# A change to a kernel

A Trainium2 kernel in raw Bass. Each change is traced through the code before it is run; then its result is given, and at the end why.

## The inputs

From the reference program:

~~~python
kernel_name = 'mk_seq_postln_d2_jaxref_r4_e9c903'
~~~

The reference program's inputs, by name, type and shape:

~~~text
L0_attn_x: float32 [8, 512, 256]
L0_attn_Wqkv: float32 [256, 768]
L0_attn_Wproj: float32 [256, 256]
L0_attn_bproj: float32 [256]
L0_attn_alpha: float32 [16]
L0_attn_beta: float32 [16]
L0_attn_gamma: float32 [16]
L0_attn_A: float32 [4, 32, 32]
L0_attn_Wphi1: float32 [4, 32, 16]
L0_attn_bphi1: float32 [4, 16]
L0_attn_Wphi2: float32 [4, 16, 4]
L0_attn_bphi2: float32 [4, 4]
L0_attn_Wpsi1: float32 [4, 32, 32]
L0_attn_bpsi1: float32 [4, 32]
L0_attn_ln_g: float32 [4, 32]
L0_attn_ln_b: float32 [4, 32]
L0_attn_Wpsi2: float32 [4, 32, 4]
L0_attn_bpsi2: float32 [4, 4]
L0_attn_mixing: float32 [4]
L0_attn_temp_scale: float32 []
L0_ffn_slot_query: float32 [1, 16, 256]
L0_ffn_d_Wq: float32 [256, 256]
L0_ffn_d_Wk: float32 [256, 256]
L0_ffn_d_Wv: float32 [256, 256]
L0_ffn_d_Wo: float32 [256, 256]
L0_ffn_d_bq: float32 [256]
L0_ffn_d_bk: float32 [256]
L0_ffn_d_bv: float32 [256]
L0_ffn_d_bo: float32 [256]
L0_ffn_c_Wq: float32 [256, 256]
L0_ffn_c_Wk: float32 [256, 256]
L0_ffn_c_Wv: float32 [256, 256]
L0_ffn_c_Wo: float32 [256, 256]
L0_ffn_c_bq: float32 [256]
L0_ffn_c_bk: float32 [256]
L0_ffn_c_bv: float32 [256]
L0_ffn_c_bo: float32 [256]
L0_ffn_e_ln_g: float32 [16, 256]
L0_ffn_e_ln_b: float32 [16, 256]
L0_ffn_e_W1: float32 [16, 256, 1024]
L0_ffn_e_b1: float32 [16, 1024]
L0_ffn_e_Wg: float32 [16, 256, 1024]
L0_ffn_e_bg: float32 [16, 1024]
L0_ffn_e_W2: float32 [16, 1024, 256]
L0_ffn_e_b2: float32 [16, 256]
L1_attn_Wq: float32 [256, 256]
L1_attn_Wk: float32 [256, 256]
L1_attn_Wv: float32 [256, 256]
L1_attn_Wo: float32 [256, 256]
L1_attn_gn_weight: float32 [256]
L1_attn_gn_bias: float32 [256]
L1_ffn_wqkv: float32 [2, 256, 1536]
L1_ffn_q_scale: float32 [2, 64]
L1_ffn_k_scale: float32 [2, 64]
L1_ffn_wo: float32 [2, 512, 256]
L1_ffn_ln_g: float32 [2, 256]
L1_ffn_ln_b: float32 [2, 256]
L1_ffn_w1: float32 [2, 256, 1364]
L1_ffn_b1: float32 [2, 1364]
L1_ffn_w2: float32 [2, 682, 256]
L1_ffn_b2: float32 [2, 256]
~~~

## The kernel

This version passes the check below. Parts that the changes do not touch are left out, as marked.

~~~python
import concourse.bass as bass
from concourse import mybir
from contextlib import ExitStack
F32 = mybir.dt.float32
BF16 = mybir.dt.bfloat16
ACT = mybir.ActivationFunctionType
ALU = mybir.AluOpType
AX = mybir.AxisListType
P = 128
SEQS, TOKENS, CH = 8, 512, 256
TILES = TOKENS // P
CHUNKS = CH // P
EPS = 1e-5
def split(ap, *sizes):
    names = "abcd"[:len(sizes)]
    return ap.rearrange(f"p ({' '.join(names)}) -> p {' '.join(names)}", **dict(zip(names, sizes)))
def spread(ap, shape):
    while len(ap.shape) < len(shape):
        ap = ap.unsqueeze(len(ap.shape))
    return ap.to_broadcast(list(shape))
# ... lines 21 to 25 left out
    def wait_ge(self, sem, value):
        if isinstance(sem, str):
            value += self.continues.get(sem, ("", 0))[1] if value else 0
            sem = self.s[sem]
        if value > self.seen.get(id(sem), 0):
            self.seen[id(sem)] = value
            self.e.wait_ge(sem, value)
class Chain:
    def __init__(self, sem):
        self.sem, self.n = sem, 0
    def up(self):
        self.n += 1
        return self.sem
class Ring:
    def __init__(self, banks, uses, counts):
        self.banks, self.place, self.uses, self.counts = banks, {u: n for n, u in enumerate(uses)}, uses, counts
    def bank(self, use):
        return self.banks[self.place[use] % len(self.banks)]
    def emptied(self, use):
        n = self.place[use] - len(self.banks)
        if n < 0:
            return None
        kind, unit, index = self.uses[n]
        name, per, first, step = self.counts[kind]
        return name, unit * per + index // step + first
class Columns:
    def __init__(self, arena, at, end):
        self.arena, self.at, self.end = arena, at, end
    def take(self, n):
        at = self.at
# ... lines 56 to 58 left out
UNITS, UNIT, HALF, HD1, H1 = 32, 4, 8, 16, 16
# ... lines 60 to 62 left out
def tasks1():
    at = {(u, t): [] for u in range(-LAG, UNITS) for t in range(TILES)}
    at[-1, 2].append(("gate", 0, 1))
    for k in range(2, 9):
        at[k // 2 - 1, 1 + 2 * (k % 2)].append(("gate", 0, k))
    for b in range(SEQS):
        at[b, 3].append(("bias", b, 0))
    for k in range(SEQS):
        if k + 1 < SEQS:
            for h in (0, 1):
                for side in (0, 1):
                    at[4 * k + 2 * h, side].append(("qk", 2 * k + 2 + h, side))
            if k:
                for t, step in enumerate(((4 * k + 1, 0), (4 * k + 1, 2), (4 * k + 1, 3), (4 * k + 3, 1))):
                    at[step].append(("v", k + 1, t))
        if k:
            b = k - 1
            at[4 * k, 0].append(("gather", b, 0))
            at[4 * k + 1, 1].append(("inverse", b, 0))
            at[4 * k + 2, 0].append(("scale", b, 0))
            at[4 * k + 2, 1].append(("scale", b, 1))
            for t, step in enumerate(((4 * k + 2, 3), (4 * k + 3, 0), (4 * k + 3, 2), (4 * k + 3, 3))):
                at[step].append(("proj", b, t))
            at[4 * k + 3, 3].append(("norm", b, 0))
            if k + 1 < SEQS:
# ... lines 88 to 107 stand in the diff
        self.whole = [r.take(2 * TOKENS) for _ in range(2)]
        self.parts = [split(r.take(3 * TOKENS // 2).bitcast(BF16), 3, TOKENS) for _ in range(2)]
        self.rows16 = [r.take(TOKENS // 2).bitcast(BF16) for _ in range(2)]
        values = [r.take(TILES * RUN)]
        self.ex = [split(r.take(UNIT * TOKENS), UNIT, TOKENS) for _ in range(3)]
        values.append(r.take(TILES * RUN))
        self.values = [split(v, TILES, RUN) for v in values]
# ... lines 115 to 123 left out
        self.factor = split(r.take(32), 4, SEQS)
        self.sums = [r.take(4 * TOKENS) for _ in range(2)]
        self.norm1 = [r.take(64) for _ in range(2)]
        here = r.at
        self.few, self.dens = r.take(64), r.take(4 * TOKENS)
        r.at = here
        g = r.take(16 + 9 * P)
        self.wqk = split(r.take(1024), CHUNKS, H1, 2 * HD1)
# ... lines 132 to 136 left out
        once = self.sums[1]
# ... lines 138 to 141 left out
        self.dens_dram = nc.dram_tensor("dens", (SEQS, 2, UNIT, 4 * TOKENS), F32).ap()
        self.at1 = tasks1()
        uses = []
        for u in range(-LAG, UNITS):
            for t in range(TILES):
                if shift_at(u, t):
                    uses.append(("shift", u + 1, 0))
                uses += [x for x in self.at1[u, t] if x[0] in MISC]
# ... lines 150 to 156 stand in the diff
            for t in range(TILES):
                yield u, t
    def bank1(self, use):
        return self.psum[:, (self.misc_early if use in self.misc_early.place else self.misc).bank(use)]
    def exp_bank1(self, k):
        late = (UNITS - LAG) * TILES * UNIT
        return 3 + k % 2 if k < late else (3, 4, 0, 1, 2)[(k - late) % 5]
    def tensor1(self, e, w):
# ... lines 165 to 167 left out
        before = None
        for u, t in self.steps1():
            for j in range(UNIT):
                n = u + LAG
                if n < UNITS:
# ... lines 173 to 175 left out
                    if k >= 3:
                        w.wait_ge("a_m", k - 2)
                    e.matmul(self.psum[:, k % 3], stack[0:STACK, 0, j, t * P:(t + 1) * P], stack[0:STACK, 1, j, :],
                             start=True, stop=True).then_inc(s["a_max"], 1)
                if u >= 0:
# ... lines 181 to 186 left out
                    elif late >= 2:
                        w.wait_ge("a_m", 4 * TILES * UNITS)
# ... lines 189 to 195 left out
            if shift_at(u, t):
                self.tensor1_task(e, w, "shift", u + 1, 0)
# ... lines 198 to 200 left out
        for kind, unit, index in TAIL:
# ... lines 202 to 205 left out
    def tensor1_values(self, e, w, u, t):
        s, b, g, k = self.s, u // 4, u % 4, u * TILES + t
        ex, v, bank = self.ex[k % 3], self.values[b % 2], self.psum[:, 5]
# ... lines 209 to 212 left out
        elif t == 0:
            w.wait_ge("a_out", u)
# ... lines 215 to 218 left out
    def tensor1_task(self, e, w, kind, unit, index):
# ... lines 220 to 222 left out
        if kind not in MISC:
            return
        use = (kind, unit, index)
        bank = self.bank1(use)
        if use in self.misc_early.place:
# ... lines 228 to 232 left out
        elif emptied and emptied[0] == "slot":
# ... lines 234 to 236 left out
        if kind == "qk":
# ... lines 238 to 249 left out
        elif kind == "shift":
# ... lines 251 to 255 left out
        elif kind == "proj":
            sums = self.sums[unit % 2]
            w.wait_ge("a_scale", 2 * unit + 2)
            w.wait_ge("l_wproj", 16)
            for g in range(2):
                at = 2 * g * TOKENS + index * P
                i = e.matmul(bank[:, 0:CH], sums[:, at:at + P], self.w1proj[:, g], start=g == 0, stop=g == 1)
            i.then_inc(s["a_proj"], 1)
        elif kind == "turn0" or kind == "turn1":
            c = 1 if kind == "turn1" else 0
            w.wait_ge("a_norm", unit + 1)
# ... lines 267 to 272 stand in the diff
            flat = lambda ap: ap.rearrange("p h s -> p (h s)")
            w.wait_ge("l_slot", 32)
            if index:
                w.wait_ge("s_blk", 1)
            for c in range(CHUNKS):
                for f in range(CHUNKS):
                    if index == 0:
                        i = e.matmul(bank[:, c * 16:c * 16 + 16], self.slot_w[0][:, f, c * P:(c + 1) * P], split(self.S("slotT"), CHUNKS, 16)[:, f], start=f == 0, stop=f == 1)
# ... lines 281 to 286 left out
        s, bank = self.s, self.psum[:, 5]
# ... lines 288 to 294 left out
    def tensor1_gate(self, e, w, k, bank):
        s, S = self.s, self.S
        ax, hid, phi, psi, dev, sq, rs, pg, psi2 = self.g_area
        qk = ax
        w.wait_ge("a_gated", GATE_IN[k])
        w.wait_ge("l_small", 16)
        if k == 1:
            i = e.matmul(bank[:, 0:P], S("a_phi1")[0:32], qk[0:32], start=True, stop=True)
        elif k == 2:
            i = e.matmul(bank[0:16, 0:P], S("a_phi2"), hid, start=True, stop=True)
        elif k == 3:
            i = e.matmul(bank[:, 0:P], S("a_A")[0:32], qk[0:32], start=True, stop=True)
# ... lines 307 to 314 left out
        elif k == 8:
            terms, place = split(psi2, 4, 4, SEQS), split(S("spread16"), 4, P)
            for j in range(4):
                i = e.matmul(split(bank[:, 0:32], 4, SEQS), place[0:16, j], terms[0:16, :, j, :], start=j == 0, stop=j == 3)
        i.then_inc(s["a_gate"], 1)
    def scalar1(self, e, w):
# ... lines 321 to 323 left out
        for u, t in self.steps1():
# ... lines 325 to 332 left out
            if shift_at(u, t):
# ... lines 334 to 337 left out
                e.activation(self.rows16[n % 2][0:ROWS * UNIT], self.bank1(("shift", n, 0))[0:ROWS * UNIT], ACT.Copy).then_inc(s["a_rows"], 1)
            for task in self.at1[u, t]:
                self.scalar1_task(e, w, *task)
        for kind, unit, index in TAIL:
# ... lines 342 to 345 left out
    def scalar1_task(self, e, w, kind, unit, index):
        s, S, bank = self.s, self.S, self.bank1((kind, unit, index)) if kind in MISC else None
        if kind == "qk":
# ... lines 349 to 352 left out
            elif n >= 2:
                w.wait_ge("a_cutv", n - 1)
            whole = self.whole[n % 2][:, 0:TOKENS]
            if index == 0:
                w.wait_ge("a_setup", 1)
                e.activation(whole, bank, ACT.Copy, scale=self.alpha[:, unit % 2:unit % 2 + 1]).then_inc(s["a_whole"], 1)
            else:
                e.activation(whole, bank, ACT.Copy).then_inc(s["a_whole"], 1)
        elif kind == "v":
# ... lines 362 to 365 left out
            e.activation(split(self.values[unit % 2][:, index, 16:RUN], H1, 32)[:, :, 0:HD1], split(bank[:, 0:CH], H1, HD1), ACT.Copy).then_inc(s["a_vr"], 1)
        elif kind == "turn1":
            w.wait_ge("a_put1", unit + 1)
            e.activation(self.xT[:, unit, 1, 1:], bank, ACT.Copy).then_inc(s["a_xTa"], 1)
        elif kind == "slot" and index == 1:
            w.wait_ge("s_mm", 2)
            e.activation(self.meet.rearrange("p a b -> p (a b)"), bank, ACT.Copy).then_inc(s["s_met"], 1)
        elif kind == "mean":
            w.wait_ge("x%d" % unit, 16)
            for c in range(CHUNKS):
                n = 2 * unit + c
                spare = self.ex[n // 4][:, n % 4] if n < 12 else split(self.sums[0], 4, TOKENS)[:, n % 4]
                i = e.activation(spare, self.xT[:, unit, c, 1:], ACT.Copy, scale=1.0 / TOKENS, accum_out=self.g_mean[:, c, unit:unit + 1])
# ... lines 379 to 383 left out
        elif kind == "gate":
# ... lines 385 to 394 left out
    def vector1(self, e, w):
        s, S = self.s, self.S
        own = self.own1 = Chain(s["a_dve"])
        w.wait_ge("l_keep", 16)
        e.tensor_scalar(self.alpha, S("a_alpha"), HD1 ** -0.5 / 0.72, None, ALU.mult).then_inc(s["a_setup"], 1)
        e.tensor_copy(self.ident16, self.ident).then_inc(own.up(), 1)
        first = EARLY1.index(("qk", 1, 0))
        for task in EARLY1[:first]:
            self.vector1_task(e, w, *task)
        self.vector1_setup(e, w)
        for task in EARLY1[first:]:
            self.vector1_task(e, w, *task)
        before = None
        for u, t in self.steps1():
            n = u + LAG
            for j in range(UNIT):
                if j == 2 and before is not None and before[1] == TILES - 1:
                    self.vector1_aside(e, w, before[0])
                if n < UNITS:
                    k = (n * TILES + t) * UNIT + j
                    w.wait_ge("a_max", k + 1)
                    e.tensor_reduce(split(self.maxima[n % 2][:, 0:16], TILES, UNIT)[:, t, j:j + 1], self.psum[:, k % 3], AX.X, ALU.max, negate=True).then_inc(s["a_m"], 1)
# ... lines 417 to 422 left out
        for kind, unit, index in TAIL:
# ... lines 424 to 428 left out
        s, S, own = self.s, self.S, self.own1
# ... lines 430 to 444 left out
    def vector1_aside(self, e, w, u):
# ... lines 446 to 449 left out
        e.tensor_copy(self.sums[b % 2][:, g * TOKENS:(g + 1) * TOKENS], self.psum[:, 5]).then_inc(s["a_out"], 1)
    def vector1_shift(self, e, w, n):
        s, own, g = self.s, self.own1, n % 4
        mx, rest = (split(self.maxima[n % 2][:, at:at + 16], TILES, UNIT) for at in (0, 16))
        out = self.shift16[g]
        w.wait_ge("a_m", 16 * (n + 1))
# ... lines 456 to 464 left out
    def vector1_task(self, e, w, kind, unit, index):
        s, own, bank = self.s, self.own1, self.bank1((kind, unit, index)) if kind in MISC else None
        if kind == "qk" and unit < 2:
            self.cut1(e, w, own, s["a_cutv"], unit, index)
        elif kind == "inverse":
            w.wait_ge("a_den_l", 16 * (unit + 1))
            e.reciprocal(self.few, self.few).then_inc(s["a_inv"], 1)
        elif kind == "scale":
            sums = self.sums[unit % 2]
            w.wait_ge("a_inv_l", 64 * (unit + 1))
            w.wait_ge("a_gated", 15)
            cols = [slice(g * TOKENS, (g + 1) * TOKENS) for g in (2 * index, 2 * index + 1)]
            for g in range(2):
                e.scalar_tensor_tensor(sums[:, cols[g]], sums[:, cols[g]], self.factor[:, 2 * index + g, unit:unit + 1], self.dens[:, cols[g]],
# ... lines 479 to 484 stand in the diff
            w.wait_ge("a_bias", unit + 1)
            e.tensor_tensor(x, x, bank[:, 0:CH], ALU.add).then_inc(s["a_x"], 1)
        elif kind == "norm":
            self.stats_of(e, w, "a_x", [4 * unit + t + 1 for t in range(TILES)], self.norm1[unit % 2], self.x_nat[:, unit], s["a_stat"])
        elif kind == "apply":
            w.wait_ge("a_rstd", unit + 1)
            self.normalise(e, self.norm1[unit % 2], self.x_nat[:, unit], s["a_norm"])
        elif kind == "turn0":
            w.wait_ge("a_put0", unit + 1)
            e.tensor_copy(self.xT[:, unit, 0, 1:], bank).then_inc(s["a_xTd"], 1)
        elif kind == "gate":
            self.vector1_gate(e, w, index, bank)
        elif kind == "slot" and index == 0:
# ... lines 498 to 502 left out
            for f in range(CHUNKS):
                i = e.tensor_tensor(self.q_blk[:, f], repeated(self.q_T[:, f], 16), spread(head_of[:, f], [P, 16, 16]), ALU.mult)
            i.then_inc(s["s_blk"], 1)
        elif kind == "slot" and index == 2:
# ... lines 507 to 521 left out
    def vector1_gate(self, e, w, k, bank):
        s, S, own, gated = self.s, self.S, self.own1, self.s["a_gated"]
# ... lines 524 to 537 left out
        elif k == 6:
            e.tensor_scalar(rs, bank[:, 0:P], 1.0 / 32, EPS, ALU.mult, ALU.add).then_inc(gated, 1)
            w.wait_ge(gated, 10)
            e.reciprocal(rs, sq).then_inc(own.up(), 1)
# ... lines 542 to 551 left out
        elif k == 8:
            e.scalar_tensor_tensor(self.factor, split(bank[:, 0:32], 4, SEQS), 1.0, spread(S("a_gamma"), [P, 4, SEQS]), ALU.add, ALU.mult).then_inc(gated, 1)
    def gpsimd1(self, e, w):
        s = self.s
        own = self.ownp1 = Chain(s["a_pool"])
# ... lines 557 to 561 left out
        w.wait_ge("a_cutv", 4)
# ... lines 563 to 575 left out
        for task in TAIL:
            self.gpsimd1_task(e, w, *task)
    def gpsimd1_task(self, e, w, kind, unit, index):
        s, own = self.s, self.ownp1
        if kind == "qk" and unit >= 2:
# ... lines 581 to 585 left out
        elif kind == "gather":
            w.wait_ge("a_out", 4 * unit + 4)
            w.wait_ge("a_gated", 15)
            if unit:
                w.wait_ge("a_inv_s", 16 * unit)
                w.wait_ge("a_scale", 2 * unit)
            for g in range(2):
                rows = split(self.sums[unit % 2][0 if g else HD1:P:32], 2, 2, TOKENS)[:, :, g]
                e.dma_start(split(self.dens_dram[unit, 0], 2, 2, TOKENS)[:, :, g], rows).then_inc(s["a_den_s"], 16)
            w.wait_ge("a_den_s", 32 * (unit + 1))
            e.dma_start(self.few, self.dens_dram[unit, 0].rearrange("j t -> (j t)").rearrange("(p n) -> p n", p=P)).then_inc(s["a_den_l"], 16)
        elif kind == "inverse":
            w.wait_ge("a_inv", unit + 1)
            e.dma_start(self.dens_dram[unit, 1].rearrange("j t -> (j t)").rearrange("(p n) -> p n", p=P), self.few).then_inc(s["a_inv_s"], 16)
            w.wait_ge("a_inv_s", 16 * (unit + 1))
            for j in range(4):
                e.dma_start(self.dens[32 * j:32 * j + 32], self.dens_dram[unit, 1, j:j + 1].to_broadcast([32, 4 * TOKENS])).then_inc(s["a_inv_l"], 16)
        elif kind == "norm":
            w.wait_ge("a_stat", unit + 1)
            self.rsqrt(e, w, self.norm1[unit % 2], s["a_rstd"])
    def sync1(self, e, w):
        s, n_before = self.s, 0
        self.load1(e, "x", 1, 2, 3, 4, 5, 6, 7)
        self.sync1_task(e, w, "qk", 0, 0)
        self.sync1_task(e, w, "qk", 0, 1)
        e.dma_start(self.wqk, split(self.dram["a_wqk"], CHUNKS, H1, 2 * HD1)).then_inc(s["l_wqk"], 16)
        self.fetch1(e, w, 0)
        self.fetch1(e, w, 1)
        self.sync1_task(e, w, "qk", 1, 0)
        self.sync1_task(e, w, "qk", 1, 1)
# ... lines 616 to 618 left out
        for u, t in self.steps1():
# ... lines 620 to 633 left out
            if t == 2 and u == 0:
                for k, name in enumerate(("d_Wq", "d_WkT")):
# ... lines 636 to 656 left out
    def sync1_task(self, e, w, kind, unit, index):
        s = self.s
        if kind != "qk":
            return
        n = 2 * unit + index
        if n < 4:
            w.wait_ge("a_cutv", n + 1)
# ... lines 664 to 666 left out
        to = self.stacks_dram[unit, index].rearrange("(n d) (h t) -> n (d h) t", d=HD1, h=HALF)
        if index == 0:
            runs = ((0, part[:, 0:3]), (3, part[:, 0:2]), (5, part[:, 0:1]))
        else:
            runs = ((0, repeated(part[:, 0], 3)), (3, repeated(part[:, 1], 2)), (5, part[:, 2:3]))
        for at, src in runs:
            e.dma_start(to[at:at + src.shape[1]].rearrange("n q t -> q n t"), src).then_inc(s["a_st%d" % index], 16)
H2, SLOTS2, EXPERTS, HIDDEN = 16, 16, 16, 1024
# ... lines 675 to 683 stand in the diff
            "h_mm", "h_v", "h_p", "h_hT", "h_zero", "q_mm", "q_x", "x_up", "x_act", "x_turn", "x_hidT", "x_down", "x_back", "x_mul", "x_out",
            "k_mm", "k_kv", "c_kb", "c_vb", "c_vo", "c_cp", "c_sc", "c_sub", "c_exp", "c_rden", "c_mul", "c_turn", "c_aT", "c_av", "c_x"]
    SEMS += ["l_e%d" % n for n in range(RING2)]
    CONTINUES = {"c_stat": ("a_stat", 8), "c_rstd": ("a_rstd", 8), "c_norm": ("a_rows", 32), "c_put0": ("a_put0", 8), "c_put1": ("a_put1", 8),
                 "c_xT0": ("a_whole", 32), "c_xT1": ("a_xTa", 8)}
    def layout2(self):
        r = Columns(self.arena, self.R, self.R + 11296)
# ... lines 691 to 696 left out
        self.wv_d = self.arena[:, wide:wide + 512 + HD1]
# ... lines 698 to 719 left out
        self.wo_d.append(split(self.arena[:, r.end:r.end + 512], 2, CH))
# ... lines 721 to 727 left out
    def tensor2_slot(self, e, w, n):
        s, ps, a, b, c = self.s, self.psum, n, n - 1, n - 2
        if n == 0:
            w.wait_ge("a_m", 512)
# ... lines 732 to 734 left out
        for t in range(2):
            if a < SEQS:
                w.wait_ge("a_xTa", a + 1)
                w.wait_ge("a_xTd", a + 1)
# ... lines 739 to 743 left out
            if 0 <= b < SEQS:
# ... lines 745 to 749 left out
                for k in range(TILES):
                    i = e.transpose(ps[:, 2 + t, k * P:(k + 1) * P], split(self.work2[b % 2][:, 0:1024], 2, TOKENS)[:, t, k * P:(k + 1) * P], self.ident)
                i.then_inc(s["s_turn"], 1)
        if c >= 0:
            w.wait_ge("s_aT", 2 * c + 2)
            w.wait_ge("a_out", 32)
# ... lines 756 to 762 left out
    def tensor2_queries(self, e, w, units):
        for unit in units:
            b, f = QUERIES[unit]
# ... lines 766 to 770 left out
    def tensor2(self, e, w):
# ... lines 772 to 775 left out
        w.wait_ge("a_out", 32)
# ... lines 777 to 789 left out
        for c in range(CHUNKS):
            i = e.transpose(ps[:, 2, c * P:(c + 1) * P], self.h2[:, c * P:(c + 1) * P], self.ident)
        i.then_inc(s["h_mm"], 1)
        w.wait_ge("h_v", 2)
        for c in range(CHUNKS):
            i = e.transpose(ps[:, 5, c * P:(c + 1) * P], self.o2[:, c * P:(c + 1) * P], self.ident)
# ... lines 796 to 801 left out
        for q in range(4):
# ... lines 803 to 819 left out
            for n in range(2):
                if q:
                    w.wait_ge("x_hidT", 2 * (q - 1) + n + 1)
                for f in range(4):
                    i = e.transpose(ps[:, 4 + n, f * P:(f + 1) * P], self.u2[:, (4 * n + f) * P:(4 * n + f + 1) * P], self.ident)
# ... lines 825 to 838 left out
            for c in range(CHUNKS):
                i = e.transpose(ps[:, 6, 256 + c * P:256 + (c + 1) * P], self.tmp2[:, c * P:(c + 1) * P], self.ident)
            i.then_inc(s["x_down"], 1)
        w.wait_ge("x_out", 5)
        for n, name in enumerate(("c_Wk", "c_Wv")):
# ... lines 844 to 848 left out
        for n in range(SEQS + 4):
            a, c, d = n, n - 2, n - 4
            if 0 <= c < SEQS:
                w.wait_ge("c_mul", c + 1)
                for pair in range(2):
                    bank = self.bank2(w, "pT%d" % pair, c)
                    for t in (2 * pair, 2 * pair + 1):
                        for f in range(CHUNKS):
                            at = (2 * (t % 2) + f) * P
                            i = e.transpose(bank[:, at:at + P], self.s2[c % 3][:, (2 * t + f) * P:(2 * t + f + 1) * P], self.ident)
# ... lines 859 to 884 left out
            if 0 <= d < SEQS:
                w.wait_ge("c_norm", d + 1)
                for k in range(CHUNKS):
                    bank = self.bank2(w, "turn%d" % k, d)
                    for t in range(TILES):
                        i = e.transpose(bank[:, t * P:(t + 1) * P], self.x_nat[:, d, t, k * P:(k + 1) * P], self.ident)
                    i.then_inc(s["c_put%d" % k], 1)
# ... lines 892 to 899 stand in the diff
        if place >= 2:
            kind, unit = uses[place - 2]
            w.wait_ge(*{"vo": ("c_cp", unit + 1), "pT0": ("c_aT", 2 * unit + 1), "pT1": ("c_aT", 2 * unit + 2), "turn0": ("c_xT0", unit + 1), "turn1": ("c_xT1", unit + 1)}[kind])
        return self.psum[:, 4 + place % 2]
    @property
    def uses2(self):
        uses = []
        for n in range(SEQS + 4):
            uses += [("pT0", n - 2), ("pT1", n - 2)] * (0 <= n - 2 < SEQS) + [("vo", n)] * (n < SEQS) + [("turn0", n - 4), ("turn1", n - 4)] * (0 <= n - 4)
# ... lines 909 to 922 left out
    def scalar2_queries(self, e, w, units):
        for unit in units:
            b, f = QUERIES[unit]
            w.wait_ge("q_mm", unit + 1)
            e.activation(self.query(b)[:, f], self.psum[:, 7], ACT.Identity, bias=self.S("c_bq")[:, f:f + 1]).then_inc(self.s["q_x"], 1)
    def scalar2(self, e, w):
        s, ps = self.s, self.psum
        self.scalar2_queries(e, w, range(FIRST_QUERIES))
        hidT = split(self.hid2, 8, P)
        for q in range(4):
            for which, out in enumerate((self.u2, self.g2)):
# ... lines 934 to 946 left out
        for n in range(SEQS + 4):
# ... lines 948 to 959 left out
            if 0 <= f < SEQS:
                w.wait_ge("c_rstd", f + 1)
                small, x = self.norm2[f % 2], self.x_nat[:, f]
                for t in range(TILES):
                    i = e.activation(x[:, t], x[:, t], ACT.Identity, scale=small[:, 32 + t:33 + t], bias=small[:, 44 + t:45 + t])
# ... lines 965 to 979 left out
    def vector2_slot(self, e, w, n):
# ... lines 981 to 1000 left out
        if a < SEQS:
            own = self.own1
            for t in range(2):
                w.wait_ge("s_exp", 2 * a + t + 1)
                e.reciprocal(st[:, 8 + t:9 + t], st[:, 4 + t:5 + t]).then_inc(own.up(), 1)
                w.wait_ge(own.sem, own.n)
                e.tensor_scalar(work[:, t], work[:, t], st[:, 8 + t:9 + t], None, ALU.mult).then_inc(s["s_norm"], 1)
    def vector2(self, e, w):
        s, S, ps, own = self.s, self.S, self.psum, self.own1
        o, h, tmp, st = self.o2, self.h2, self.tmp2, self.st2
        w.wait_ge("s_turn", 2 * SEQS)
        e.tensor_tensor(o, S("d_bo"), S("slot"), ALU.add).then_inc(own.up(), 1)
        w.wait_ge("h_mm", 1)
        e.tensor_tensor(self.headsT, split(ps[:, 6], 4, P), spread(S("d_bv"), [P, 4, P]), ALU.add).then_inc(s["h_v"], 1)
        e.tensor_copy(self.chosen[0:EXPERTS], spread(self.ident[0:EXPERTS, 0:EXPERTS], [EXPERTS, EXPERTS, 32])).then_inc(own.up(), 1)
# ... lines 1016 to 1053 left out
        for n, (bias, scale) in enumerate((("c_bk", 0.25), ("c_bv", 1.0))):
            w.wait_ge("k_mm", n + 1)
            for f in range(CHUNKS):
                i = e.tensor_scalar(self.kvT[:, n, f], ps[:, n, f * P:(f + 1) * P], S(bias)[:, f:f + 1], scale, ALU.add, ALU.mult)
            i.then_inc(s["k_kv"], 1)
        w.wait_ge("k_kv", 2)
        for f in range(CHUNKS):
            kb = split(self.kvT[:, 0, f], SEQS, SLOTS2).unsqueeze(2).to_broadcast([P, SEQS, 2, SLOTS2])
            i = e.tensor_tensor(split(self.kblk[:, f].rearrange("p b c -> p (b c)"), SEQS, 2, SLOTS2), kb, spread(repeated(S("pair_of"), SEQS), [P, SEQS, 2, SLOTS2]), ALU.mult)
        i.then_inc(s["c_kb"], 1)
        for n in range(SEQS + 2):
            a, b, c = n, n - 1, n - 2
            if 0 <= b < SEQS:
# ... lines 1067 to 1070 left out
                e.reciprocal(rden, den).then_inc(s["c_rden"], 1)
            if a < SEQS:
# ... lines 1073 to 1079 left out
                e.tensor_tensor(x.rearrange("p (g r s) -> p r g s", r=4, s=SLOTS2), scores, spread(split(mx, 4, 16), [P, 4, 16, SLOTS2]), ALU.subtract).then_inc(s["c_sub"], 1)
# ... lines 1081 to 1090 left out
    def gpsimd2(self, e, w):
        s, st, own = self.s, self.st2, self.ownp1
# ... lines 1093 to 1102 left out
        for n in range(SEQS + 2):
            if n < SEQS:
                x = split(self.s2[n % 3][:, 0:1024], 64, SLOTS2)
                w.wait_ge("c_rden", n + 1)
                e.tensor_tensor(x, x, spread(self.s2[n % 3][:, 1152:1216], [P, 64, SLOTS2]), ALU.mult).then_inc(s["c_mul"], 1)
# ... lines 1108 to 1117 left out
    def gpsimd2_values(self, e, w, b):
        w.wait_ge("k_kv", 2)
        for f in range(CHUNKS):
            vb = split(self.kvT[:, 1, f], SEQS, SLOTS2)[:, b]
            i = e.tensor_tensor(split(self.vblk[b][:, f], 8, SLOTS2), repeated(vb, 8), spread(self.S("head_at"), [P, 8, SLOTS2]), ALU.mult)
        i.then_inc(self.s["c_vb"], 1)
    def sync2(self, e, w):
# ... lines 1125 to 1135 left out
        w.wait_ge("a_xTd", SEQS)
        w.wait_ge("a_xTa", SEQS)
# ... lines 1138 to 1141 left out
        for n, name in enumerate(("e_b1", "e_bg")):
# ... lines 1143 to 1150 left out
    def expert2(self, e, o):
        m, x = ORDER2[o]
        e.dma_start(self.ring2[o % RING2], self.dram[m][x]).then_inc(self.s["l_e%d" % (o % RING2)], 16)
H3, HD3 = 8, 32
SLOTS3 = SEQS + 3
class Block3:
    SEMS = ["l_r", "l_decay"]
# ... lines 1158 to 1164 stand in the diff
    def layout3(self):
        ring = Columns(self.arena, self.ring2_at, self.R + 22336)
        self.wq3, self.wkv3, self.wo3 = split(ring.take(512), CHUNKS, CH), split(ring.take(1024), CHUNKS, 2 * CH), split(ring.take(512), CHUNKS, CH)
        self.decay3 = [split(ring.take(1024), CHUNKS, TOKENS) for _ in range(2)]
        low = Columns(self.arena, self.R, self.R + 8224)
        self.a3 = [split(low.take(4 * TOKENS), 4, TOKENS) for _ in range(2)]
        self.qk3 = [split(r.take(2048), 2, CHUNKS, TOKENS) for r in (low, ring)]
# ... lines 1172 to 1179 left out
        for n in range(SLOTS3):
            uses += [("q", n, 0), ("q", n, 1), ("k", n, 0), ("k", n, 1), ("nat", n, 0), ("nat", n, 1)] * (n < SEQS)
            uses += [("turn0", n - 3, 0), ("turn1", n - 3, 0)] * (0 <= n - 3 < SEQS - 3)
        self.ring3 = Ring([0, 1], uses, {
            "turn0": ("r_xTb", 1, 1, 1), "turn1": ("r_xTa", 1, 1, 1), "q": ("r_qk", 4, 1, 1), "k": ("r_qk", 4, 3, 1), "nat": ("r_vn", 2, 1, 1)})
# ... lines 1185 to 1188 left out
    def tensor3_last(self, e, w):
# ... lines 1190 to 1200 left out
        w.wait_ge("r_a", 8 * SEQS)
# ... lines 1202 to 1206 left out
        w.wait_ge("r_mean", SEQS)
# ... lines 1208 to 1212 left out
    def tensor3_slot(self, e, w, n):
# ... lines 1214 to 1234 left out
        if b is not None:
            self.tensor3_y(e, w, b, 1)
            w.wait_ge("r_a", 8 * b + 8)
# ... lines 1238 to 1257 left out
        bank = self.bank3(w, kind, b, g)
# ... lines 1259 to 1263 left out
        bank = self.bank3(w, "nat", b, pair)
# ... lines 1265 to 1269 left out
    def tensor3_keys(self, e, w, b, g):
        w.wait_ge("r_qk", 4 * b + 3 + g)
        bank = self.psum[:, 2 + g]
        for t in range(TILES):
            i = e.transpose(bank[:, t * P:(t + 1) * P], self.qk3[b % 2][:, 1, g, t * P:(t + 1) * P], self.ident)
        i.then_inc(self.s["r_kt"], 1)
    def tensor3_state(self, e, w, b, g):
# ... lines 1277 to 1279 left out
        w.wait_ge("r_a", 8 * b + 4)
        bank = self.psum[:, 2 + g]
# ... lines 1282 to 1284 left out
    def tensor3_own(self, e, w, b, g):
        qk = self.qk3[b % 2]
        w.wait_ge("r_qk", 4 * b + 4)
# ... lines 1288 to 1292 left out
        elif g == 0:
            w.wait_ge("r_kn", 2 * b + 2)
            w.wait_ge("r_mean", b)
            if b >= 2:
                w.wait_ge("r_x", 2 * (b - 1))
        else:
            w.wait_ge("r_a", 8 * b + 4)
            w.wait_ge("r_mask", 2 * b + 2)
        for t in range(TILES):
            cols = slice(t * P, (t + 1) * P)
            for j in range(4):
                r = slice(32 * j, 32 * j + 32)
                i = e.matmul(self.psum[:, 2 + j, cols], qk[r, 1, g, cols], qk[r, 0, g, cols], start=True, stop=True)
        i.then_inc(self.s["r_own"], 1)
    def tensor3_y(self, e, w, b, g):
        qk, vn, a, s3, bank = self.qk3[b % 2], self.vn3[b % 2], self.a3[g], self.state3[g], self.psum[:, 6 + g]
# ... lines 1309 to 1314 left out
        w.wait_ge("r_a", 8 * b + 4 * g + 4)
        for t in range(1, TILES):
            cols = slice(t * P, (t + 1) * P)
            e.matmul(bank[:, cols], s3[:, t - 1], qk[:, 0, g, cols], start=t == 1, stop=False, skip_group_check=True)
        for t in range(TILES):
            cols = slice(t * P, (t + 1) * P)
            for j in range(4):
                i = e.matmul(bank[32 * j:32 * j + 32, cols], vn[:, t, g * P + 32 * j:g * P + 32 * j + 32], a[:, j, cols],
                             start=False, stop=True, skip_group_check=True)
        i.then_inc(self.s["r_y"], 1)
    def tensor3_stat(self, e, w, b):
        w.wait_ge("r_sq", 2 * b + 2)
# ... lines 1327 to 1333 left out
        yn, bank = self.yn3[b % 2], self.psum[:, 5 if last else 4 + pair]
# ... lines 1335 to 1342 left out
    def tensor3_turn(self, e, w, b, c):
# ... lines 1344 to 1354 left out
        for t in range(TILES):
            i = e.transpose(bank[:, t * P:(t + 1) * P], self.x_nat[:, b, t, c * P:(c + 1) * P], self.ident)
# ... lines 1357 to 1367 left out
    def scalar3_norm(self, e, w, b):
        small, x = self.norm3[b % 2], self.x_nat[:, b]
        w.wait_ge("r_rstd", b + 1)
        for t in range(TILES):
            i = e.activation(x[:, t], x[:, t], ACT.Identity, scale=small[:, 32 + t:33 + t], bias=small[:, 44 + t:45 + t])
        i.then_inc(self.s["r_norm"], 1)
    def scalar3_heads(self, e, w, b):
        for g in range(2):
# ... lines 1376 to 1378 left out
            e.activation(self.yn3[b % 2][:, g], self.psum[:, 6 + g], ACT.Identity, scale=self.st3[:, g, 14:15], bias=self.st3[:, g, 16:17]).then_inc(self.s["r_yn"], 1)
# ... lines 1380 to 1422 left out
        x, bank = self.x_nat[:, b, 2 * pair:2 * pair + 2], 5 if b == SEQS - 1 else 4 + pair
# ... lines 1424 to 1451 left out
    def vector3_decay(self, e, w, kind, b, g):
# ... lines 1453 to 1457 left out
        e.tensor_tensor(self.qk3[b % 2][:, side, g], self.psum[:, self.ring3.bank((kind, b, g))], self.decay3[side][:, g], ALU.mult).then_inc(self.s["r_qk"], 1)
    def vector3_state(self, e, w, b, g):
# ... lines 1460 to 1462 left out
        e.tensor_tensor(self.state3[g], split(self.psum[:, 2 + g, 0:3 * P], 3, P), repeated(self.S("same_head32"), 3), ALU.mult).then_inc(self.s["r_mask"], 1)
    def vector3_own(self, e, w, b, g):
# ... lines 1465 to 1467 left out
        for j in range(4):
            e.tensor_tensor(split(self.a3[g][:, j], TILES, P), split(self.psum[:, 2 + j], TILES, P), repeated(self.S("causal"), TILES), ALU.mult).then_inc(self.s["r_a"], 1)
    def vector3_sums(self, e, w, b, g):
        own, st = self.own1, self.st3[:, g]
# ... lines 1472 to 1476 left out
        e.scalar_tensor_tensor(st[:, 7:8], st[:, 6:7], st[:, 6:7], st[:, 7:8], ALU.mult, ALU.add).then_inc(self.s["r_sq"], 1)
    def vector3_mean(self, e, w, b):
        own, st = self.own1, self.st3
        w.wait_ge("r_stat", b + 1)
        e.tensor_scalar(st[:, :, 8:10], split(self.psum[:, 2, 0:4], 2, 2), 1.0 / HD3, None, ALU.mult).then_inc(self.s["r_mean"], 1)
        w.wait_ge("r_mean", b + 1)
# ... lines 1483 to 1486 left out
        own, st, S = self.own1, self.st3, self.S
# ... lines 1488 to 1507 left out
        own, small = self.ownp1, self.norm3[b % 2]
# ... lines 1509 to 1514 left out
    def gpsimd3_state(self, e, w, b, g):
        own, s3 = self.ownp1, self.state3[g]
        w.wait_ge("r_mask", 2 * b + g + 1)
# ... lines 1518 to 1521 left out
        own, st = self.ownp1, self.st3
# ... lines 1523 to 1526 left out
    def sync3(self, e, w):
# ... lines 1528 to 1532 left out
        for n, name in enumerate(("decay_q", "decay_k")):
# ... lines 1534 to 1540 left out
PARTS_MLP = [
    [[(4, "gate", 5)], [(4, "lin", 1)], [(4, "lin", 2), (0, "shift", 0)], [(4, "lin", 3)]],
    [[(5, "lin", 5)], [(5, "lin", 4), (1, "hT", 0)], [(1, "hT", 1), (5, "down", 0)], [(5, "down", 1)]],
    [[], [(6, "down", 2), (6, "down", 3)], [(2, "gate", 0)], [(2, "gate", 1)]],
    [[(3, "gate", 2)], [(3, "lin", 0), (7, "back", 0)], [(7, "back", 1), (3, "gate", 3)], [(3, "gate", 4)]]]
PARTS_LAST = {(1, 2): [("shift", 0)], (1, 4): [("hT", 0), ("hT", 1)]}
LIN_AT = (0, 1, 2, 3, 5, 4)
def mlp_pieces(slot, part):
    found = []
    for since, kind, index in PARTS_MLP[(slot - MLP_FIRST) % MLP_STEP][part - 1]:
        m = (slot - MLP_FIRST - since) // MLP_STEP
        if m == MLPS - 1 and kind in ("shift", "hT"):
            continue
        if 0 <= m < (SEQS if kind == "back" else MLPS):
            found.append((m, kind, index))
    return found + [(MLPS - 1, kind, index) for kind, index in PARTS_LAST.get((slot - MLP_STEP * (MLPS - 1) - MLP_FIRST, part), ())]
def halves_before(i):
    return i - -(-i // TILES)
class Block4:
    SEMS = ["m_shifted", "l_wqk4", "l_wv4", "l_wo4", "l_w1", "l_w2", "l_rot", "t_qa", "t_rn", "m_hTa", "m_gelu", "m_half", "m_hp", "m_gate", "m_lin", "m_w2", "t_o"]
    CONTINUES = {
# ... lines 1562 to 1566 left out
        "t_rden": ("a_xTd", 8), "t_pTd": ("s_add", 16), "t_x": ("a_x", 48), "t_norm": ("s_norm", 16), "m_stat": ("a_stat", 24), "m_norm": ("a_norm", 8),
        "m_hTd": ("s_neg", 16), "m_hid": ("k_kv", 2), "m_xw": ("s_gath", 8), "m_yTd": ("x_out", 5), "f_add": ("a_m", 544), "f_stat": ("a_prep", 32),
        "f_norm": ("a_out", 48), "m_rstd": ("a_rstd", 24), "m_bias": ("c_mul", 8), "f_rstd": ("s_bias", 8), "t_rotary": ("a_cutp", 44)}
    def layout4(self):
# ... lines 1571 to 1590 left out
        for n in range(SLOTS4):
            b, c = n - 1, n - 2
            for part in (1, 2, 3, 4):
                if part == 1 and 0 <= b < TILES4:
                    uses += [("q", b, 0), ("k", b, 0)]
                uses += [(kind, m, index) for m, kind, index in mlp_pieces(n, part) if kind != "shift" and (kind != "down" or index % 2 == 0)]
# ... lines 1597 to 1603 left out
    def emptied4(self, w, kind, m, index):
        place = self.ring4.place[kind, m, index] - 4
        if place < 0:
            return
        kind, m, index = self.ring4.uses[place]
        w.wait_ge(*{
            "q": ("t_qp", m + 1), "k": ("t_kT", m + 1), "s": ("t_max", 4 * m + index + 1), "w": ("t_pTa" if index % 2 else "t_pTd", 2 * m + index // 2 + 1),
            "back": ("m_yTa" if index else "m_yTd", m + 1), "hT": ("m_hTa" if index else "m_hTd", m + 1), "down": ("m_xw", 2 * m + index // 2 + 1),
            "gate": ("m_gelu", 6 * m + index + 1), "lin": ("m_hid", 6 * m + LIN_AT[index % len(LIN_AT)] + 1)}[kind])
# ... lines 1613 to 1686 left out
    def tensor4_turn(self, e, w, i, side):
        bank = self.bank4("qk"[side], i, 0)
        self.emptied4(w, "qk"[side], i, 0)
# ... lines 1690 to 1693 left out
        for pair in range(PAIRS):
            at = side * 512 + pair * P
            k = e.transpose(bank[:, pair * P:(pair + 1) * P], self.work4[i % 2][:, at:at + P], self.ident)
# ... lines 1697 to 1713 left out
    def tensor4_weights(self, e, w, i, pair):
        windows = (0, 1) if i % TILES else (1,)
        bank = split(self.bank4("w", i, pair), 2, 2, P)
# ... lines 1717 to 1722 left out
        for hh in range(2):
            for n in windows:
                k = e.transpose(bank[:, hh, n], pr[:, 2 * pair + hh, n * P:(n + 1) * P], self.ident)
        k.then_inc(self.s["t_pT"], 1)
    def tensor4_attend(self, e, w, i):
        first = i % TILES == 0
# ... lines 1729 to 1731 left out
        if not first:
            w.wait_ge("t_x", i)
        for pair in range(PAIRS):
# ... lines 1735 to 1739 left out
            if first:
# ... lines 1741 to 1744 left out
            for hh in range(2):
                for half, (bank, n) in enumerate(((5, 1), (2, 0))):
# ... lines 1747 to 1749 left out
            for hh in range(2):
                for half, (bank, n) in enumerate(((5, 0), (2, 1))):
# ... lines 1752 to 1764 left out
    def tensor4_mlp(self, e, w, slot, part):
        s = self.s
        for m, kind, index in mlp_pieces(slot, part):
# ... lines 1768 to 1794 left out
            else:
# ... lines 1796 to 1799 left out
                for c in range(CHUNKS):
# ... lines 1801 to 1803 left out
                    for half in range(2):
                        rows, cols = slice(64 * half, 64 * half + 64), slice(256 * half, 256 * half + 256)
                        i = e.matmul(bank[rows, 0:256], weights[:, c, 0:64], self.hT[:, c, cols], start=c == 0, stop=c == 1, skip_group_check=True)
                i.then_inc(s["m_gate" if kind == "gate" else "m_lin"], 1)
# ... lines 1808 to 1847 left out
        at, pr, rden = 0 if i % TILES else P, split(self.probs[i % 2][:, 0:2048], H4, 2 * P), self.probs[i % 2][:, 2064:2072]
# ... lines 1849 to 1870 left out
        at = 0 if i % TILES else P
# ... lines 1872 to 1879 left out
        at = 0 if i % TILES else 1
# ... lines 1881 to 1884 left out
    def scalar4_mlp(self, e, w, slot, part):
        s, S = self.s, self.S
        for m, kind, index in mlp_pieces(slot, part):
# ... lines 1888 to 1894 left out
            elif kind == "hT" and index:
                w.wait_ge("m_hp", 2 * m + 2)
                w.wait_ge("l_late", 16)
                e.activation(self.hT[:, 1], bank, ACT.Identity, bias=S(f"l_b{l}")[:, 1:2], scale=S(f"l_g{l}")[:, 1:2]).then_inc(s["m_hTa"], 1)
# ... lines 1899 to 1949 left out
    def vector4_divide(self, e, w, i):
        at = 0 if i % TILES else P
# ... lines 1952 to 1954 left out
        e.reciprocal(rden, den).then_inc(self.s["t_rden"], 1)
# ... lines 1956 to 1961 left out
        at, rn = 0 if i % TILES else P, self.work4[i % 2][:, 2064:2072]
# ... lines 1963 to 2007 left out
    def vector4_scale(self, e, w, i):
# ... lines 2009 to 2012 left out
        e.tensor_tensor(x, x, spread(work[:, 2072:2080], [P, H4, HD4]), ALU.mult).then_inc(self.s["t_norm"], 1)
    def vector4_weights(self, e, w, i, pair):
        b4 = split(self.bank4("w", i, pair), 2, 2, P)
        at = 0 if i % TILES else 1
# ... lines 2017 to 2021 left out
        s, S, own = self.s, self.S, self.own1
# ... lines 2023 to 2031 left out
        for m, kind, index in mlp_pieces(slot, part):
# ... lines 2033 to 2067 left out
        s, own, b, some = self.s, self.own1, m % SEQS, slice(2 * pair, 2 * pair + 2)
# ... lines 2069 to 2095 left out
        s, own, work = self.s, self.ownp1, self.work4[n % 2]
# ... lines 2097 to 2111 left out
        for at, scales in ((0, rot[:, 1024:1152]), (512, rot[:, 1152:1280])):
# ... lines 2113 to 2200 left out
class Program(Block1, Block2, Block3, Block4):
# ... lines 2202 to 2205 left out
    def build(self):
# ... lines 2207 to 2210 left out
        with ExitStack() as ctx:
# ... lines 2212 to 2214 left out
            self.psum = ctx.enter_context(nc.psum_tensor("banks", [P, 8, 512], F32))
# ... lines 2216 to 2232 left out
        self.ident = self.S("identity")
# ... lines 2234 to 2239 left out
        group, at, n = self.small_at[name]
# ... lines 2241 to 2280 left out
        stats, mv, own = split(small[:, 0:24], TILES, 6), split(small[:, 24:32], TILES, 2), self.own1
# ... lines 2282 to 2289 left out
        own, mv = self.ownp1, split(small[:, 24:32], TILES, 2)
# ... lines 2291 to 2344 left out
def _layouts(inp):
    import numpy as np
    I = {k: np.asarray(v) for k, v in inp.items()}
    A = {k[8:]: v for k, v in I.items() if k.startswith("L0_attn_")}
    D = {k[7:]: v for k, v in I.items() if k.startswith("L0_ffn_")}
    R = {k[8:]: v for k, v in I.items() if k.startswith("L1_attn_")}
    L = {k[7:]: v for k, v in I.items() if k.startswith("L1_ffn_")}
# ... lines 2352 to 2395 left out
    small["slot"] = np.tile(D["slot_query"][0], (8, 1))
# ... lines 2397 to 2409 left out
    for l in range(2):
# ... lines 2411 to 2423 left out
        qk = np.stack([L["q_scale"][l], L["k_scale"][l]])
# ... lines 2425 to 2431 left out
    at, groups = {}, {}
# ... lines 2433 to 2436 left out
        at[n] = (group, sum(q.shape[1] for q in parts), a.shape[1])
# ... lines 2438 to 2451 left out
~~~

## The check

Each version is built for the chip and then run in the instruction-level simulator with its race detector on. The run must end, and the outputs must be finite and agree with the reference within bounds. A version can fail by a data race, a semaphore race, a deadlock, NaN or inf, wrong values, a read of memory that it has not written, or a refusal by the build. The simulator fills memory that was never written with NaN and refuses most reads of bytes that still belong to an earlier tile.

## Change 1, to the kernel above

~~~diff
--- before.py
+++ after.py
@@ -88,20 +88,23 @@
                 at[4 * k + 4, 0].append(("apply", b, 0))
                 at[4 * k + 4, 1].append(("turn0", b, 0))
                 at[4 * k + 4, 3].append(("turn1", b, 0))
+    for g, (first, second) in enumerate((((30, 0), (30, 1)), ((30, 2), (30, 3)), ((31, 1), (31, 2)))):
+        at[first].append(("dent", SEQS - 1, g))
+        at[second].append(("denb", SEQS - 1, g))
     for n, step in enumerate(((3, 0), (3, 2), (3, 3))):
         at[step].append(("slot", 0, n))
     return at
 GATE_IN, GATE_OUT = (1, 2, 3, 4, 5, 6, 8, 12, 14), (2, 3, 4, 5, 6, 7, 9, 13, 15)
 EARLY1 = [("qk", 0, 0), ("mean", 0, 0), ("mean", 1, 0), ("qk", 0, 1), ("mean", 2, 0), ("qk", 1, 0), ("mean", 3, 0), ("qk", 1, 1), ("v", 0, 0), ("v", 0, 1),
           ("mean", 4, 0), ("v", 0, 2), ("v", 0, 3), ("mean", 5, 0), ("v", 1, 0), ("v", 1, 1), ("mean", 6, 0), ("v", 1, 2), ("v", 1, 3), ("mean", 7, 0), ("gate0", 0, 0)]
-MISC = ("qk", "v", "shift", "gate", "slot", "proj", "turn0", "turn1")
+MISC = ("qk", "v", "shift", "gate", "slot", "proj", "turn0", "turn1", "dent", "denb")
 def shift_at(u, t):
     return 0 <= u + 1 < UNITS and t == (1 if u >= 0 else 0)
 class Block1:
     SEMS = ["a_made_p", "a_setup", "a_max", "a_exp", "a_av", "a_shift", "a_qk", "a_v", "a_proj", "a_put0", "a_put1", "a_gate", "a_e", "a_whole", "a_vr",
             "a_rows", "a_xTa", "a_m", "a_prep", "a_out", "a_scale", "a_x", "a_xTd", "a_cutv", "a_cutp", "a_gated", "a_inv", "a_stat", "a_rstd", "a_norm", "a_bias",
             "a_dve", "a_pool", "a_st0", "a_st1", "a_fetch0", "a_fetch1", "a_fetch2", "a_fetch3", "a_shl0", "a_shl1", "a_shl2", "a_shl3", "a_sho0", "a_sho1",
-            "a_den_s", "a_den_l", "a_inv_s", "a_inv_l"]
+            "a_den_s", "a_den_l", "a_inv_s", "a_inv_l", "a_dt", "a_db", "a_dx"]
     def layout1(self):
         nc, r = self.nc, Columns(self.arena, self.R, self.END)
         self.w1qkv = split(r.take(1536), CHUNKS, 3, CH)
@@ -150,7 +153,8 @@
         uses += [x for x in TAIL if x[0] in MISC]
         self.misc = Ring([7, 6], uses, {
             "qk": ("a_whole", 2, 1, 1), "v": ("a_vr", 4, 1, 1), "shift": ("a_rows", 1, 1, 1), "gate": ("a_gated", 0, 1, 1), "slot": ("slot", 0, 0, 1),
-            "proj": ("a_x", 4, 1, 1), "turn0": ("a_xTd", 1, 1, 1), "turn1": ("a_xTa", 1, 1, 1)})
+            "proj": ("a_x", 4, 1, 1), "turn0": ("a_xTd", 1, 1, 1), "turn1": ("a_xTa", 1, 1, 1),
+            "dent": ("a_inv", 0, SEQS, 1), "denb": ("a_dx", 0, 1, 1)})
         self.misc_early = Ring([7, 6, 5], [x for x in EARLY1 if x[0] in MISC], self.misc.counts)
     def steps1(self):
         for u in range(-LAG, UNITS):
@@ -267,6 +271,18 @@
             for t in range(TILES):
                 i = e.transpose(bank[:, t * P:(t + 1) * P], self.x_nat[:, unit, t, c * P:(c + 1) * P], self.ident)
             i.then_inc(s["a_put%d" % c], 1)
+        elif kind == "dent":
+            w.wait_ge("a_out", 4 * unit + index + 1)
+            for t in range(TILES):
+                at = index * TOKENS + t * P
+                i = e.matmul(bank[:, 4 * t:4 * t + 4], self.sums[unit % 2][:, at:at + P], self.ident[:, (0 if index % 2 else HD1):P:32], start=True, stop=True)
+            i.then_inc(s["a_dt"], 1)
+        elif kind == "denb":
+            w.wait_ge("a_inv", SEQS + index)
+            for t in range(TILES):
+                at = index * TOKENS + t * P
+                i = e.transpose(bank[:, t * P:(t + 1) * P], self.dens[:, at:at + P], self.ident)
+            i.then_inc(s["a_db"], 1)
         elif kind == "gate":
             self.tensor1_gate(e, w, index, bank)
         elif kind == "slot":
@@ -479,6 +495,21 @@
                                        ALU.mult, ALU.mult).then_inc(own.up(), 1)
             w.wait_ge(own.sem, own.n)
             e.tensor_tensor(sums[:, cols[0]], sums[:, cols[0]], sums[:, cols[1]], ALU.add).then_inc(s["a_scale"], 1)
+        elif kind == "dent":
+            w.wait_ge("a_dt", index + 1)
+            w.wait_ge("a_inv_s", 16 * unit)
+            few = self.few[:, 16 * index:16 * index + 16]
+            e.reciprocal(few, bank[:, 0:16]).then_inc(own.up(), 1)
+            w.wait_ge(own.sem, own.n)
+            e.tensor_copy(split(self.dens[:, index * TOKENS:(index + 1) * TOKENS], 4 * TILES, 32), spread(few, [P, 4 * TILES, 32])).then_inc(s["a_inv"], 1)
+        elif kind == "denb":
+            cols = [self.sums[unit % 2][:, g * TOKENS:(g + 1) * TOKENS] for g in (index - 1, index)]
+            w.wait_ge("a_db", index + 1)
+            w.wait_ge("a_out", 4 * unit + index + 1)
+            e.scalar_tensor_tensor(cols[1], cols[1], self.factor[:, index, unit:unit + 1], bank, ALU.mult, ALU.mult).then_inc(s["a_dx"], 1)
+            if index % 2:
+                w.wait_ge("a_dx", index + 1)
+                e.tensor_tensor(cols[0], cols[0], cols[1], ALU.add).then_inc(s["a_scale"], 1)
         elif kind == "proj":
             x = self.x_nat[:, unit, index]
             w.wait_ge("a_proj", 4 * unit + index + 1)
@@ -675,9 +706,8 @@
 RING2, EARLY2 = 10, 6
 ORDER2 = [(m, 4 * q + j) for q in range(4) for m in ("e_W1", "e_Wg", "e_W2") for j in range(4)]
 QUERIES = [(b, f) for b in range(SEQS) for f in range(CHUNKS)]
-TAIL = [("gather", 7, 0), ("apply", 6, 0), ("s", 0, 0), ("turn0", 6, 0), ("turn1", 6, 0), ("s", 1, 0), ("inverse", 7, 0), ("s", 2, 0), ("s", 3, 0), ("scale", 7, 0), ("scale", 7, 1),
-        ("proj", 7, 0), ("proj", 7, 1), ("proj", 7, 2), ("proj", 7, 3), ("norm", 7, 0), ("s", 4, 0), ("apply", 7, 0), ("s", 5, 0), ("turn0", 7, 0), ("turn1", 7, 0),
-        ("s", 6, 0), ("s", 7, 0), ("s", 8, 0), ("s", 9, 0)]
+TAIL = [("apply", 6, 0), ("s", 0, 0), ("dent", 7, 3), ("turn0", 6, 0), ("turn1", 6, 0), ("denb", 7, 3), ("s", 1, 0), ("proj", 7, 0), ("proj", 7, 1), ("proj", 7, 2), ("proj", 7, 3),
+        ("norm", 7, 0), ("s", 2, 0), ("apply", 7, 0), ("s", 3, 0), ("turn0", 7, 0), ("turn1", 7, 0), ("s", 4, 0), ("s", 5, 0), ("s", 6, 0), ("s", 7, 0), ("s", 8, 0), ("s", 9, 0)]
 FIRST_QUERIES = 4
 class Block2:
     SEMS = ["l_slot", "l_dw", "l_cw", "l_eb", "s_mm", "s_blk", "s_met", "s_con", "s_sc", "s_turn", "s_take", "s_add", "s_neg", "s_norm", "s_gath", "s_exp", "s_aT", "s_bias",
@@ -892,8 +922,7 @@
             if n == SEQS + 1:
                 self.tensor3_slot(e, w, 0)
     def queries_in(self, q, place):
-        unit = FIRST_QUERIES + 4 * q + place
-        return (unit,) if unit < len(QUERIES) else ()
+        return (FIRST_QUERIES + 3 * q + place,) if place < 3 else ()
     def bank2(self, w, kind, unit):
         uses = self.uses2
         place = uses.index((kind, unit))
@@ -1158,7 +1187,7 @@
     CONTINUES = {
         "r_pq": ("a_qk", 32), "r_nat": ("a_v", 32), "r_kt": ("a_exp", 512), "r_st": ("a_shift", 32), "r_own": ("a_av", 128), "r_y": ("a_max", 512), "r_stat": ("a_gate", 9),
         "r_wo": ("a_proj", 32), "r_put0": ("a_put0", 16), "r_put1": ("a_put1", 16),
-        "r_qk": ("a_m", 512), "r_mask": ("a_out", 32), "r_a": ("a_scale", 16), "r_sq": ("a_cutv", 4), "r_mean": ("a_inv", 8),
+        "r_qk": ("a_m", 512), "r_mask": ("a_out", 32), "r_a": ("a_scale", 16), "r_sq": ("a_cutv", 4), "r_mean": ("a_inv", 11),
         "r_var": ("a_setup", 1), "r_yn": ("a_e", 512), "r_coef": ("s_con", 1), "r_x": ("a_x", 32), "r_sn": ("a_stat", 16), "r_norm": ("s_met", 1),
         "r_vn": ("a_vr", 32), "r_kn": ("q_x", 16), "r_xTa": ("a_xTa", 16), "r_xTb": ("a_whole", 40),
         "r_cum": ("a_cutp", 28), "r_rs": ("a_bias", 8), "r_rstd": ("a_rstd", 16)}
~~~

### Trace

1. Hunks in order.
- `tasks1`: adds ("dent",7,g) and ("denb",7,g), g=0..2, at (30,0)/(30,1), (30,2)/(30,3), (31,1)/(31,2).
- `MISC` gains both kinds; `SEMS` gains `a_dt`, `a_db`, `a_dx`.
- `misc` Ring (banks 7, 6): counts for both kinds.
- `tensor1_task`: dent reads `sums[1]` and `ident`; denb transposes `dens`.
- `vector1_task`: dent writes `few`, `dens`, `a_inv`; denb writes `sums[1]`, `a_dx`, `a_scale`.
- `TAIL`: drops gather, inverse and both scales of unit 7; adds dent 3 and denb 3; moves `s` slots.
- `queries_in`: 3 per q instead of 4.
- `r_mean` base 8 to 11.

2. Task placement. For k=7 the list at (30,0) is scale(6,0), dent 0; (30,1) is scale(6,1), denb 0; (30,2) dent 1; (30,3) proj(6,0), denb 1; (31,0) proj(6,1); (31,1) dent 2; (31,2) proj(6,2), denb 2; (31,3) proj(6,3), norm 6. `steps1` reaches u=31, so each is issued. Gather, inverse and scale in `tasks1` cover b=k-1, 0 to 6, so unit 7 is handled only by the new kinds.

3. Semaphore names. Three more against the 256 on the core, of which some are reserved. The printed `SEMS` lists hold about 130 names with the new ones; some declarations are left out. Nothing printed puts the total over the limit.

4. Ring places, p = place of turn1(5): turn1 5 (p), shift 30 (p+1), dent0 (p+2), shift 31 (p+3), denb0 (p+4), dent1 (p+5), proj60 (p+6), denb1 (p+7), proj61 (p+8), dent2 (p+9), proj62 (p+10), denb2 (p+11), proj63 (p+12), dent3 (p+13), turn0 6 (p+14), turn1 6 (p+15), denb3 (p+16), proj70 (p+17). The count tuple is (name, per, first, step).
- denb0 reuses dent0's bank: `a_inv` >= 0+0+8. Inverse 0..6 give 7, so dent0 makes it 8. Exact.
- proj60 waits `a_dx` >= 1; proj61 waits `a_x` 25; dent2 waits `a_dx` 2; dent3 waits `a_dx` 3; turn1 6 waits `a_inv` 11, which dent3 makes; proj71 waits `a_dx` 4.
`a_inv` comes on the copy, which follows `w.wait_ge(own.sem, own.n)` after the reciprocal that reads the bank, so the read has finished. `a_dx` is on the instruction that reads the bank. Each reuse is covered. Eight uses are added, an even number, so proj 7 and turn 7 keep their former banks; later blocks that start on banks 6 and 7 see the same final owners.

5. Dent values. The removed gather took rows `0 if g else HD1` with g the parity of the column group; dent takes `ident[:, (0 if index % 2 else HD1):P:32]`, even group 16, 48, 80, 112, odd group 0, 32, 64, 96. Same selection. `lhsT.T @ rhs` gives bank[token, 4t+j] = denominator of row block j at token t*128+token. K=128, M=128, N=4, all fp32 into PSUM: legal. The matmul reads all 128 rows of `sums`; would a NaN row spoil it? The proj matmul already contracts all 128 rows after a multiply by `factor`, so every row is finite in the passing code. Four `start=True` groups in one bank: per the Trainium skill's PSUM page `first_mm` clears bits, not data, and no group is open when the next starts. Closed.

6. Dens layout. The copy fills column (4t+j)*32+r with few[4t+j], so column t*128+32j+r. The transpose of each 128 columns gives bank[32j+r, t*128+token] = reciprocal for row block j. The old broadcast put row j in `dens[32*j:32*j+32]`. Identical. `few` columns reach 64, its size; `dens` reaches 2048, its size.

7. Denb arithmetic. `factor[:, index, unit]` matches the old `2*index+g`. PSUM is the only PSUM tensor input; output is SBUF fp32. For index 1: groups 0 and 1 are added into group 0; for index 3: 2 and 3 into group 2. Proj reads `2*g*TOKENS`, groups 0 and 2. The adds wait `a_dx` 2 and 4, so both products have finished. For index 0 the list also builds `sums[:, -512:0]`, an empty slice that no instruction uses; whether the builder accepts forming it is not printed. Numpy-like slicing would give an empty view. This stays a residual risk.

8. Order on `dens` and `few`. Scale(6,0) reads dens 0:1024; its two products complete before its add through `own`. Dent0 then writes 0:512. Dent1 writes 512:1024. Scale(6,1) reads 1024:2048 at (30,1) with the same wait; dent2 writes 1024:1536 at (31,1), dent3 the rest. DMA writes of unit 6 finished before scale through `a_inv_l` 448. `few` is read by the outgoing DMA of unit 6; dent waits `a_inv_s` >= 112 = 16*7, all increments so far. The PE reads dens only after `a_inv` 8+index, and no later DVE write touches those columns within the phase.

9. Order on `sums[1]`. Dent g waits `a_out` 29+g. The aside for unit 28 comes in (29,0), 29 in (30,0), 30 in (31,0): dent0 at (30,0), dent1 at (30,2), dent2 at (31,1) are all after. Dent3 needs 32, from the last aside, whose place after the loop is left out. DVE rewrites a group only after `a_db`, which follows `a_dt` of the same group, so PE reads are over.

10. Deadlock trips. (30,0): PE dent0 has its `a_out`; DVE dent0 waits `a_dt` 1. (30,1): PE issues shift 31, then denb0 waiting on DVE's previous step; DVE waits `a_db` 1. The j loop's PE work in each step comes before the tasks. TAIL: PE dent3 waits `a_dx` 3 (done in the loop) and `a_out` 32; turn0 6 needs `a_norm` 7 from apply 6, first in DVE's tail; turn1 6 needs `a_inv` 11 from DVE dent3, placed before DVE turn0 6; denb3 waits `a_xTd` 7 from DVE turn0, which precedes DVE denb3. No cycle.

11. Counts. `a_scale`: 14 from units 0..6, then denb1 and denb3 give 16; proj 7 waits 2*7+2=16 and `r_a` starts at 16. `a_inv`: 7+4=11, matching `r_mean`. Could a left-out block 4 entry also continue `a_inv`, needing 19? Lines 1562 to 1566 are not shown; the printed entries contain none. The final counts of the removed tasks on `a_den_s`, `a_den_l`, `a_inv_s`, `a_inv_l` are waited only inside gather, inverse and scale in the printed code, and unit 7's forms are gone together.

12. TAIL order. s0 remains ahead of unit 7's final work; slots 1 to 3 moved after use of `dens`. No old pairing of a slot before a live buffer has been reversed unfavourably: dens and sums of unit 7 die earlier. s6 still follows turn 6, s7 follows turn 7, s1 to s5 need earlier transposes only.

13. `queries_in`. Old: q=0..2 with four places, 4..15. New: q=0..3 with three, 4,5,6 then 7,8,9 then 10,11,12 then 13,14,15. All 12 appear once and in order if places run 0 to 3. Totals of `q_mm`/`q_x` stay 16, matching `r_kn` at 16. Query work now reaches q=3; any loads guarded by those counts are left out, so an overwrite or a stall there cannot be formed from print.

14. Weighing. No printed line breaks. The riskiest new access is dent's write over `dens` beside scale 6, closed by the `own` wait inside scale and the disjoint halves. What remains is the empty slice, q=3 queries, and unprinted continuations of `a_inv`. The forecast is a pass.

Verdict before the run: it passes the check (chance of passing: 77 in 100).

### Result

The version passed the check. It also gave the right result on a Trainium2 chip.

## Why change 1 passed

A near version failed with a data race:

~~~text
PsumBankConflict: PSUM bank conflict (core 0): DVE READ(banks) and the earlier PE WRITE(banks) both use PSUM bank 6, partitions 0-31, and nothing orders them: the earlier instruction is PE instruction #1991 and engine DVE is only synchronized with PE instructions through #1983.
Prior Instruction I-3362 :  PE Matmult out=[dt.float32@banks_set+3456:[[4096, 128], [1, 128]]] in=[dt.float32@arena_set+16418:[[53184, 128], [1, 128]], dt.float32@arena_set+7040:[[53184, 128], [1, 128]]] start_tensor_calc=True stop_tensor_calc=True is_transpose=True tile_size=(128, 128) tile_position=(0, 0)  update:S[a_put1]++1
[cut]
~~~

From that version to this one:

~~~diff
--- before.py
+++ after.py
@@ -155,5 +155,5 @@
             "qk": ("a_whole", 2, 1, 1), "v": ("a_vr", 4, 1, 1), "shift": ("a_rows", 1, 1, 1), "gate": ("a_gated", 0, 1, 1), "slot": ("slot", 0, 0, 1),
             "proj": ("a_x", 4, 1, 1), "turn0": ("a_xTd", 1, 1, 1), "turn1": ("a_xTa", 1, 1, 1),
-            "dent": ("a_inv", 0, 1, SEQS), "denb": ("a_dx", 0, 1, 1)})
+            "dent": ("a_inv", 0, SEQS, 1), "denb": ("a_dx", 0, 1, 1)})
         self.misc_early = Ring([7, 6, 5], [x for x in EARLY1 if x[0] in MISC], self.misc.counts)
     def steps1(self):
~~~

The weak point is PSUM reuse in the two-bank ring. `emptied` unpacks `name, per, first, step` and waits for `unit * per + index // step + first`. With `"dent": ("a_inv", 0, SEQS, 1)`, dent 3 yields `a_inv` >= 8 + 3 = 11. Inverses 0 to 6 give 7, and dents 0 to 3 raise it to 11. Each dent's increment sits on the copy behind the wait for `e.reciprocal(few, bank[:, 0:16])`, so the bank has been read.

The near version had `1, SEQS`: 3 // 8 + 1 = 1, met long before. Denb 0 to 2 also follow a dent in their bank, but `w.wait_ge("a_inv", SEQS + index)` protects them there. Turn1 of unit 6, two places after dent 3, had only the ring count. The message names a transpose updating `a_put1` in bank 6 and a DVE read ordered after PE only through #1983. From #1991 back, four turn1 and four turn0 transposes leave #1983 as dent 3's last matmul, so the read is likely dent 3's reciprocal.

The rule, from the code and message: the next writer of a bank must be ordered after its reader, here by a wait for a count that shows the read has finished. The Trainium skill's PSUM page makes such an overlap a hardware error too. The near version on a chip: not run. This version gave the right result there.

The trace in hindsight. The forecast was right. Step 4 decided it: it read the tuple order correctly and reached "turn1 6 waits `a_inv` 11, which dent3 makes", the wait whose lack broke the near version. Step 12 is false in "s1 to s5 need earlier transposes only": for `c >= 0`, thus from s2 on, `tensor2_slot` also waits `s_aT` and `a_out` 32. Steps 9, 11, 12 and 13 rested partly on left-out lines: the last aside, other `a_inv` continuations, slot buffers and query loads. The passing run settles those, and step 7's empty slice. Step 14 ranked the `dens` overwrite as the riskiest access, while the near run points to bank reuse after dent 3.

To carry over. When new uses join a PSUM bank ring, evaluate the reuse-count tuple in its unpacking order for each use, and look first at a successor whose own waits do not already cover the previous reader.
